# A change to a kernel

A Trainium2 kernel in raw Bass. Each change is traced through the code before it is run; then its result is given, and at the end why.

## The inputs

From the reference program:

~~~python
kernel_name = 'mk_cond_resid_d1_seqx_r2_8d1098'
_drawn_inputs = setup_inputs
def setup_inputs(seed: int=0):
    np.random.seed(seed)
    _w = jnp.asarray
    def _rec_inputs():
        import jax
        import jax.numpy as jnp
        _rk = jax.random.key(seed)
        x = -0.0003929 + 0.9999 * jax.random.normal(jax.random.fold_in(_rk, 1), (64, 128, 2048), jnp.float32)
        _lenS = 128 - jax.random.randint(jax.random.fold_in(_rk, 7), (64,), 0, max(1, 128 // 4) + 1, jnp.int32)
        _lenS2 = 128 - jax.random.randint(jax.random.fold_in(_rk, 8), (64,), 0, max(1, 128 // 4) + 1, jnp.int32)
        itok_B_8_3872 = jax.random.randint(jax.random.fold_in(_rk, 11), (64,), 8, 3873, jnp.int32)
        return (x, itok_B_8_3872)
    x, itok_B_8_3872 = _rec_inputs()
    def _L0_cond_setup():
        import math
        import jax, jax.numpy as jnp
        import numpy as np
        H, N, B, L = (128, 64, 16, 2048)
        DT_MIN, DT_MAX = (0.001, 0.1)
        def _get_kernel(log_dt, C, log_A_real, A_imag, length):
            Cc = C[..., 0] + 1j * C[..., 1]
            dt = jnp.exp(log_dt)
            A = -jnp.exp(log_A_real) + 1j * A_imag
            dtA = A * dt[:, None]
            P = dtA[:, :, None] * jnp.arange(length, dtype=jnp.float32)
            Cs = Cc * (jnp.exp(dtA) - 1.0) / A
            K = 2.0 * jnp.einsum('hn,hnl->hl', Cs, jnp.exp(P)).real
            return K
        key = jax.random.key(seed)
        ks = jax.random.split(key, 6)
        u = jax.random.normal(ks[0], (B, H, L), dtype=jnp.float32)
        length = jax.random.randint(ks[1], (B,), 0, L)
        log_dt = jax.random.uniform(ks[2], (H,), dtype=jnp.float32) * (math.log(DT_MAX) - math.log(DT_MIN)) + math.log(DT_MIN)
        C = jax.random.normal(ks[3], (H, N, 2), dtype=jnp.float32)
        log_A_real = jnp.log(0.5 * jnp.ones((H, N), dtype=jnp.float32))
        A_imag = math.pi * jnp.broadcast_to(jnp.arange(N, dtype=jnp.float32), (H, N))
        D = jax.random.normal(ks[4], (H,), dtype=jnp.float32)
        return {'u': u, 'length': length, 'log_dt': log_dt, 'C': C, 'log_A_real': log_A_real, 'A_imag': A_imag, 'D': D}
    _L0_cond_all = _L0_cond_setup()
    _L0_cond_in = {k: v for k, v in _L0_cond_all.items() if k in ('log_dt', 'C', 'log_A_real', 'A_imag', 'D')}
    del _L0_cond_all
    return {'x': x, 'itok_B_8_3872': itok_B_8_3872, 'L0_cond_log_dt': _L0_cond_in['log_dt'], 'L0_cond_C': _L0_cond_in['C'], 'L0_cond_log_A_real': _L0_cond_in['log_A_real'], 'L0_cond_A_imag': _L0_cond_in['A_imag'], 'L0_cond_D': _L0_cond_in['D']}
def setup_inputs(seed=0):
    import zlib
    import numpy as np
    out = dict(_drawn_inputs(seed))
    spreads = {'L0_cond_log_A_real': (-0.6931471824645996, 0.2)}
    factors = {}
    for name, (base, spread) in spreads.items():
        noise = np.random.default_rng([zlib.crc32(name.encode()), seed]).standard_normal(out[name].shape)
        drawn = base * np.exp(spread * noise) if base else spread * noise
        out[name] = jnp.asarray(drawn.astype(out[name].dtype))
    for name, factor in factors.items():
        out[name] = (out[name] * factor).astype(out[name].dtype)
    return out
~~~

## The kernel

This version passes the check below. Parts that the changes do not touch are left out, as marked.

~~~python
import math
from contextlib import ExitStack
import concourse.bass as bass
from concourse import mybir
ALU = mybir.AluOpType
ACT = mybir.ActivationFunctionType
F32 = mybir.dt.float32
F32R = mybir.dt.float32r
I32 = mybir.dt.int32
B, H, L, N = 64, 128, 2048, 64
P = 128
BLK = 128
CHUNK = 2 * BLK
HALF = L // 2
CPH = HALF // CHUNK
NC = 2 * CPH
SQ = 16
SLOTS = 6
GROUPS = H // SLOTS
KROW = 384
PAD = BLK - 1
POWERS = [2 ** k for k in range(11)]
NPOW = len(POWERS)
# ... lines 24 to 43 stand in the diff
        def sb(name, shape, dt=F32):
            return ctx.enter_context(nc.sbuf_tensor(name, shape, dt))
        def sem(name):
            return ctx.enter_context(nc.semaphore(name))
        krows = nc.dram_tensor("krows", [H, KROW], F32)
# ... lines 49 to 51 left out
        dall = sb("dall", [P, H])
        dsel = sb("dsel", [P, 1])
        ilen = sb("ilen", [P, 1], I32)
        flen = sb("flen", [P, 1])
        ex0 = sb("ex0", [P, 1 + N])
        wide = sb("wide", [P, 3 * NPOW * N])
# ... lines 58 to 78 stand in the diff
        xall = sb("xall", [P, SLOTS, HALF])
        xs = [xall[:, i, :] for i in range(SLOTS)]
        room = sb("room", [P, 8, NC * B])
# ... lines 82 to 92 left out
        pf = [sb("pf0", [P, 2, CHUNK]), room[:, 7].rearrange("p (a q) -> p a q", a=2)]
        fhi = [sb(f"fhi{i}", [P, CHUNK], F32R) for i in range(2)]
        flo = [sb(f"flo{i}", [P, CHUNK], F32R) for i in range(2)]
        traw = [sb(f"traw{i}", [P, CHUNK]) for i in range(2)]
        thi = [sb(f"thi{i}", [P, CHUNK], F32R) for i in range(2)]
        tlo = [sb(f"tlo{i}", [P, CHUNK], F32R) for i in range(2)]
        npn = NPOW * N
        def view(t, a=0):
            return t[:, a:a + npn].rearrange("p (k n) -> p k n", n=N)
# ... lines 102 to 110 stand in the diff
            return ctx.enter_context(nc.psum_tensor(name, [P, 512], F32))
        xt = [bank("xt_even"), bank("xt_odd")]
# ... lines 113 to 118 stand in the diff
        s_prm = sem("s_prm")
        s_ca = sem("s_ca")
        s_len = sem("s_len")
        s_pool0 = sem("s_pool0")
# ... lines 123 to 127 left out
        s_lam = sem("s_lam")
        s_ex0 = sem("s_ex0")
# ... lines 130 to 151 stand in the diff
        s_tr = sem("s_tr")
        s_et = sem("s_et")
# ... lines 154 to 168 left out
        s_ulo = sem("s_ulo")
# ... lines 170 to 173 left out
        s_elo = sem("s_elo")
        s_eod = sem("s_eod")
        s_fhi = sem("s_fhi")
        s_flo = sem("s_flo")
        s_thi = sem("s_thi")
        s_tlo = sem("s_tlo")
        s_pred = sem("s_pred")
        s_pf = sem("s_pf")
        x_v = x.rearrange("b h (m f t) -> h f b m t", f=2, t=CHUNK)
        o_v = out.rearrange("b h (m f t) -> h f b m t", f=2, t=CHUNK)
        def groups(eng, body):
            for j in range(SLOTS):
                body(0, j)
            with eng.Fori(1, GROUPS - 1) as g:
                for j in range(SLOTS):
                    body(g, j)
            for h in range((GROUPS - 1) * SLOTS, H):
                body(h // SLOTS, h % SLOTS)
# ... lines 192 to 195 left out
        def chan(g, j):
            return g * SLOTS + j
        def chunks(t):
# ... lines 199 to 232 stand in the diff
            sp.dma_start(prm[:, 0:1], log_dt.rearrange("(h a) -> h a", a=1)).then_inc(s_prm, 16)
            sp.dma_start(prm[:, 1:1 + N], log_A_real).then_inc(s_prm, 16)
            sp.dma_start(cin[:], C.rearrange("h n c -> h (n c)")).then_inc(s_ca, 16)
            sp.dma_start(aim[:], A_imag).then_inc(s_ca, 16)
            sp.dma_start(dall[:], D.rearrange("(a h) -> a h", a=1).broadcast_to([P, H])).then_inc(s_len, 16)
            for f in range(2):
                sp.dma_start(ilen[f * B:(f + 1) * B, :], length.rearrange("(b a) -> b a", a=1)).then_inc(s_len, 16)
# ... lines 240 to 243 left out
            def store(g, j, m=slice(0, CPH)):
                for f in range(2):
                    sp.dma_start(o_v[chan(g, j), f, :, m],
                                 xs[j][f * B:(f + 1) * B, :].rearrange("p (m t) -> p m t", t=CHUNK)[:, m]
                                 ).then_inc(s_out[j], 16)
# ... lines 249 to 269 stand in the diff
                if exists(g, j, 2):
                    sp.wait_ge(s_intra, h + 1)
                    load_t(*on(g, j, 2))
# ... lines 273 to 279 stand in the diff
                sp.wait_ge(s_pred, 2 * H - 1 + part)
                store(*last, slice(part * CPH // 2, (part + 1) * CPH // 2))
            for j in range(SLOTS):
                sp.wait_ge(s_out[j], 32 * len(range(j, H, SLOTS)) + (32 if j == last[1] else 0))
        @block.gpsimd
        def _(pool):
            done = [0]
            def link(ins):
                done[0] += 1
                ins.then_inc(s_gp, 1)
                pool.wait_ge(s_gp, done[0])
            link(pool.memset(zpad[:], 0.0))
            link(pool.memset(ident[:], 0.0))
            link(pool.affine_select(out=ident[:], in_=ident[:], compare_op=ALU.not_equal, fill=1.0, base=0,
# ... lines 294 to 299 stand in the diff
            c_re = cin[:].rearrange("p (n c) -> p c n", c=2)[:, 0, :]
# ... lines 301 to 307 stand in the diff
            link(pool.tensor_tensor(t3, c_im, ar, ALU.mult))
            link(pool.tensor_tensor(g_im, c_re, ai, ALU.mult))
            link(pool.tensor_tensor(g_im, g_im, t3, ALU.add))
            pool.wait_ge(s_norm, 2)
            pool.tensor_tensor(g_re, g_re, norm, ALU.mult).then_inc(s_g, 1)
            pool.tensor_tensor(g_im, g_im, norm, ALU.mult).then_inc(s_g, 1)
# ... lines 314 to 338 stand in the diff
                    pool.wait_ge(s_y, 2 * chan(g, j) - 2)
                pool.tensor_tensor(flo[j % 2][:], pf[j % 2][:, 1, ::-1], fhi[j % 2][:].bitcast(F32),
                                   ALU.subtract).then_inc(s_flo, 1)
            def t_low(g, j):
                pool.wait_ge(s_thi, chan(g, j) + 1)
                pool.tensor_tensor(tlo[j % 2][:], traw[j % 2][:, ::-1], thi[j % 2][:].bitcast(F32),
# ... lines 345 to 355 stand in the diff
                if exists(g, j, -2):
# ... lines 357 to 368 stand in the diff
        @block.scalar
        def _(act):
            def copy(dst, src):
                return act.activation(dst, src, ACT.Copy)
            def x_high(g, j):
                act.wait_ge(s_tr, 2 * chan(g, j) + 1)
                copy(uhi[j % 3][:], xt[0][:]).then_inc(s_uhi, 1)
            def x_odd(g, j):
                act.wait_ge(s_tr, 2 * chan(g, j) + 2)
                copy(uod[j % 3][:], xt[1][:]).then_inc(s_uod, 1)
            act.wait_ge(s_arg, 1)
            for k in range(1, len(POWERS[::2])):
                act.activation(arg[:, k, :], arg[:, 0, :], ACT.Copy, scale=float(POWERS[2 * k])).then_inc(s_arg, 1)
# ... lines 382 to 385 left out
            act.activation(sn.rearrange("p k n -> p (k n)"), flat, ACT.Sin)
            act.activation(sh.rearrange("p k n -> p (k n)"), flat, ACT.Sin, scale=0.5).then_inc(s_sin, 1)
# ... lines 388 to 407 stand in the diff
            def e_odd(g, j):
                copy(eod[j % 2][:], e_bank(j)[:, P:2 * P]).then_inc(s_eod, 1)
            def f_high(g, j):
                act.wait_ge(s_pf, chan(g, j) + 1)
                if exists(g, j, -2):
                    act.wait_ge(s_y, 2 * chan(g, j) - 2)
                copy(fhi[j % 2][:], pf[j % 2][:, 1, ::-1]).then_inc(s_fhi, 1)
            def t_high(g, j):
                act.wait_ge(s_t[j % 2], 16 * (chan(g, 0) // 2 + j // 2 + 1))
                copy(thi[j % 2][:], traw[j % 2][:, ::-1]).then_inc(s_thi, 1)
# ... lines 418 to 429 left out
            def z_high(g, j):
                act.wait_ge(s_states, chan(g, j) + 1)
                copy(zhi[j % 2][:, B:], vb[j % 2][:, B:NC * B]).then_inc(s_zhi, 1)
            def slot(g, j):
                here, one, two = (g, j), on(g, j, 1), on(g, j, 2)
                has0, has1, has2 = exists(g, j, 0), exists(g, j, 1), exists(g, j, 2)
                if has0:
                    turn_evens(*here)
                if has1:
# ... lines 439 to 444 stand in the diff
                if has2:
# ... lines 446 to 456 stand in the diff
            groups(act, slot)
        @block.vector
        def _(dve):
            done = [0]
            def link(ins):
                done[0] += 1
                ins.then_inc(s_dve, 1)
                dve.wait_ge(s_dve, done[0])
            def less(dst, src, high):
                return dve.tensor_tensor(dst, src, high.bitcast(F32), ALU.subtract)
            def x_low(g, j):
                dve.wait_ge(s_uhi, chan(g, j) + 1)
                less(ulo[j % 3][:], xt[0][:], uhi[j % 3][:]).then_inc(s_ulo, 1)
# ... lines 470 to 490 left out
            def combine(lo, hi):
                m, s, f, re, im, t = (v[:, lo:hi, :] for v in (mag, sh, sn, lre, lim, view(q1)))
                link(dve.scalar_tensor_tensor(out=t, in0=s, scalar=-2.0, in1=s, op0=ALU.mult, op1=ALU.mult))
                dve.tensor_tensor(im, m, f, ALU.mult)
                link(dve.tensor_tensor(t, m, t, ALU.mult))
                dve.tensor_tensor(re, m, t, ALU.add).then_inc(s_lam, 1)
# ... lines 497 to 521 left out
            def take_turns(ins):
                done[0] += 1
                ins.then_inc(s_dve, 1)
                dve.wait_ge(s_dve, done[0] - 1)
            n = len(POWERS[::2]) * N
            k, r, q, src = whole[:, 0:n], q2[:, 0:n], q3[:, 0:n], arg[:, 0:len(POWERS[::2]), :].rearrange("p k n -> p (k n)")
            for step in range(5):
                take_turns(reduced_angle(step))
                if step == 0:
                    dve.wait_ge(s_arg, len(POWERS[::2]))
# ... lines 532 to 548 stand in the diff
            l1i = lim[:, 0, :]
            dve.wait_ge(s_g, 2)
            dve.tensor_tensor(t1, l1i, g_im, ALU.mult)
            dve.tensor_tensor(t3, l1i, g_re, ALU.mult)
# ... lines 553 to 601 stand in the diff
            def choose(g, j, part):
                a = part * 512
                dve.memset(tick[:, part:part + 1], 0.0)
                dve.copy_predicated(xs[j][:, a:a + 512], mask[:, a:a + 512], yb[j % 2][part][:]).then_inc(s_pred, 1)
# ... lines 606 to 633 left out
            def slot(g, j):
                h = chan(g, j)
                here, one, two, back = (g, j), on(g, j, 1), on(g, j, 2), on(g, j, -1)
                has0, has1, has2, hasb = exists(g, j, 0), exists(g, j, 1), exists(g, j, 2), exists(g, j, -1)
# ... lines 638 to 644 left out
                if has1:
                    pairs(*one)
                if has0:
                    z_low(*here)
# ... lines 649 to 659 stand in the diff
                dve.wait_ge(s_y, 2 * H - 1 + part)
                choose((H - 1) // SLOTS, (H - 1) % SLOTS, part)
        @block.tensor
        def _(pe):
            pe.wait_ge(s_pool0, 1)
            def keep_warm(n, bank):
                for _ in range(n):
                    pe.transpose(bank[:, 0:P], ident[:], ident[:])
            def turn_x(g, j, par):
# ... lines 669 to 671 left out
                for c in range(CPH):
                    b = 2 * c + par
                    mm = pe.transpose(xt[par][:, c * P:(c + 1) * P], xs[j][:, b * BLK:(b + 1) * BLK], ident[:])
# ... lines 675 to 701 left out
            def toep_even(g, j, c):
                k, b = j % 2, slice(c * P, (c + 1) * P)
                if c == 0:
                    if exists(g, j, -1):
                        pe.wait_ge(s_tlo, chan(g, j))
                    else:
                        pe.wait_ge(s_tlo0, 1)
                    if exists(g, j, -2):
                        pe.wait_ge(s_pred, 2 * chan(g, j) - 2)
                three(y_cols(g, j, c), uhi[j % 3][:, b], ulo[j % 3][:, b], thi[k][:], tlo[k][:], c % 2 == 0, False)
            def toep_odd(g, j, c):
                k, b = j % 2, slice(c * P, (c + 1) * P)
                mm = pe.matmul(y_cols(g, j, c)[:, BLK:2 * BLK], uod[j % 3][:, b], traw[k][:, :BLK - 1:-1], start=False,
                               stop=False, skip_group_check=True)
                if c == CPH - 1:
                    mm.then_inc(s_intra, 1)
            def from_state(g, j, c):
# ... lines 719 to 722 left out
                mm = three(y_cols(g, j, c), zhi[k][:, b], zlo[k][:, b], fhi[k][:], flo[k][:], False, c % 2 == 1)
                if c % 2:
                    mm.then_inc(s_y, 1)
            def slot(g, j):
                here, one, two = (g, j), on(g, j, 1), on(g, j, 2)
                has0, has1, has2 = exists(g, j, 0), exists(g, j, 1), exists(g, j, 2)
                if has1:
                    chunk_sums(*one)
# ... lines 731 to 804 stand in the diff
_INS = ['x', 'itok_B_8_3872', 'L0_cond_log_dt', 'L0_cond_C', 'L0_cond_log_A_real', 'L0_cond_A_imag', 'L0_cond_D']
def kernel(**inputs):
# ... lines 807 to 820 left out
~~~

## The check

Each version is built for the chip and then run in the instruction-level simulator with its race detector on. The run must end, and the outputs must be finite and agree with the reference within bounds. A version can fail by a data race, a semaphore race, a deadlock, NaN or inf, wrong values, a read of memory that it has not written, or a refusal by the build. The simulator fills memory that was never written with NaN and refuses most reads of bytes that still belong to an earlier tile. The race detector takes semaphore waits and drains, with what follows from them, as order. Queue order serves between TensorE's matmuls and transposes, except in the row-tile case below; on another engine it does not order a compute instruction's write after an earlier compute instruction's read, whatever the distance. It also counts as data races, when nothing orders them, two engines on one PSUM bank and 32-partition quadrant, reads included; two matmuls from different row tiles of one tiling mode into one bank and quadrant; and two Pool instructions in which different Q7 cores both read or both write the same 16 partitions, the cores being counted from each operand's start partition. A wait on an engine's compute instruction covers its earlier compute instructions. Most reads of SBUF or PSUM bytes last written under another tensor's name are refused, padding included.

## Change 1, to the kernel above

~~~diff
--- before.py
+++ after.py
@@ -24,20 +24,19 @@
 R_POW = POWERS.index(CHUNK)
 A_POW = POWERS.index(SQ)
 EVERY = (NC - 1) * B
-XSPLIT = 40
 BANKS = 5
-STEPS = [("bsel", 8), ("bsel", 12), ("Yk", 8), ("Yk", 12), ("Y2", 8), ("Y2", 12), ("Y1", 8), ("Y1", 12),
-         ("Yk", 0), ("Yk", 4), ("bsel", 0), ("bsel", 4), ("Y1", 0), ("Y1", 4), ("Y2", 0), ("Y2", 4),
-         ("K", 0), ("K", 4), ("K", 8), ("K", 12),
-         ("B1", 8), ("B1", 12), ("B2", 8), ("B2", 12), ("B1", 0), ("B1", 4), ("B2", 0), ("B2", 4),
-         ("X1", 8), ("X1", 12), ("X2", 8), ("X2", 12), ("X1", 0), ("X1", 4), ("X2", 0), ("X2", 4), ("R", 0), ("R", 4)]
-FOR_K = [t for t, (name, _) in enumerate(STEPS) if name in ("bsel", "Yk")]
-T_K = STEPS.index(("K", 0))
-T_R = STEPS.index(("R", 0))
-T_END = len(STEPS)
-WARM_TABLES, WARM_LOOP = 32, 18
-BY_VECTOR = [STEPS.index(k) for k in [("B2", 4), ("X1", 12), ("X2", 12), ("X1", 4),
-                                          ("X2", 4), ("R", 0), ("R", 4)]]
+STEPS = [("R", 0), ("R", 1),
+         ("B1", 12), ("B2", 12), ("X1", 12), ("X2", 12), ("Y1", 12), ("Y2", 12),
+         ("B1", 8), ("B2", 8), ("X1", 8), ("X2", 8), ("Y1", 8), ("Y2", 8),
+         ("Y1", 0), ("Y1", 4), ("Y2", 0), ("Y2", 4),
+         ("B1", 0), ("B1", 4), ("X1", 0), ("X1", 4),
+         ("B2", 0), ("B2", 4), ("X2", 0), ("X2", 4)]
+T_K = len(STEPS)
+K_GROUPS = [range(0, 1), range(1, 5), range(5, 9), range(9, 13), range(13, 16)]
+SIGNED = ("X2", "Y1")
+ROWS = ("B1", "B2", "X1", "Y1")
+BY_VECTOR = [STEPS.index(k) for k in [("X1", 0), ("B2", 0), ("X2", 0)]]
+WARM = 16
 def s4d_kernel(nc, x, length, log_dt, C, log_A_real, A_imag, D, out):
     ctx = ExitStack()
     with ctx:
@@ -58,21 +57,21 @@
         em1 = sb("em1", [P, N])
         small = sb("small", [P, 7, N])
         lre_flat = sb("lre", [P, NPOW * N])
-        NY = sb("NY", [P, SQ, 3, N])
-        NR = sb("NR", [P, 3, 4, N])
+        NXY = sb("NXY", [P, SQ, 2, 3, N])
+        mag_flat = sb("mag", [P, NPOW * N])
+        NR = sb("NR", [P, 2, 3, 2, N])
+        sgn = sb("sgn", [P, 2])
         ksb = sb("ksb", [P, SQ, P])
         ident = sb("ident", [P, P])
-        W1 = sb("W1", [P, 2, SQ, H])
+        W1 = sb("W1", [P, 2, H, SQ])
         W2 = sb("W2", [P, 2, SQ, H])
-        B1 = sb("B1", [P, SQ, H])
-        B2 = sb("B2", [P, SQ, H])
-        Yk = sb("Yk", [P, H, SQ])
+        B1 = sb("B1", [P, H, SQ])
+        B2 = sb("B2", [P, H, SQ])
         q1 = sb("q1", [P, NPOW * N])
         q2 = sb("q2", [P, NPOW * N])
         q3 = sb("q3", [P, NPOW * N])
         q4 = sb("q4", [P, NPOW * N])
         RV = sb("RV", [P, 8, H])
-        bsel = sb("bsel", [P, SQ, H])
         tick = sb("tick", [P, 2])
         zpad = sb("zpad", [P, PAD])
         mask = sb("mask", [P, HALF], I32)
@@ -102,9 +101,10 @@
         arg = view(q4)
         lre = view(lre_flat[:])
         NB = room[:].rearrange("p s t -> p (s t)").rearrange("p (i c n) -> p i c n", i=SQ, n=N)
-        NX = xall[:, 3:SLOTS, :].rearrange("p s t -> p (s t)").rearrange("p (i c n) -> p i c n", i=SQ, n=N)
-        w2_flat = W2[:].rearrange("p a i h -> p (a i h)")
-        mag, sn, sh = (view(w2_flat, q * npn) for q in range(3))
+        mag = view(mag_flat[:])
+        sn, sh = (view(ksb[:].rearrange("p g t -> p (g t)"), q * npn) for q in range(2))
+        bsel = xall[:, 4:6, :].rearrange("p s t -> p (s t)").rearrange("p (h i) -> p h i", i=SQ)
+        nb_temps = [xall[:, 4 + q // 2, q % 2 * (HALF // 2):(q % 2 + 1) * (HALF // 2)] for q in range(4)]
         ang, lim = view(wide), view(wide, npn)
         whole = wide[:, 2 * npn:3 * npn]
         def bank(name):
@@ -113,6 +113,8 @@
         vb = [bank(f"v{i}") for i in range(2)]
         yb = [[bank(f"y{i}{k}") for k in range(2)] for i in range(2)]
         pro = [vb[0], vb[1], yb[0][0], yb[0][1], yb[1][0]]
+        k_banks = [vb[1], yb[0][0], yb[1][0], yb[0][1], yb[1][1]]
+        w0 = yb[1][1][:, CHUNK:CHUNK + 4 * SQ].rearrange("p (w a b) -> p w a b", w=2, a=2)
         turns = yb[1][1][:, 0:2 * 4 * N].rearrange("p (c k n) -> p c k n", c=2, n=N)
         l1r, norm, g_re, g_im, t1, t2, t3 = (small[:, i, :] for i in range(7))
         ar, ai = ex0[:, 1:1 + N], aim[:]
@@ -130,22 +132,28 @@
         s_norm = sem("s_norm")
         s_g = sem("s_g")
         s_nb = sem("s_nb")
-        s_ny = sem("s_ny")
-        s_nx = sem("s_nx")
-        s_nxp = sem("s_nxp")
+        s_nxy = sem("s_nxy")
         s_turns = sem("s_turns")
         s_tlo0 = sem("s_tlo0")
-        s_yneg = sem("s_yneg")
-        s_xneg = sem("s_xneg")
+        s_xdup = sem("s_xdup")
+        s_xydup = sem("s_xydup")
+        s_blate = sem("s_blate")
         s_bdup = sem("s_bdup")
         s_fill = [sem(f"s_fill{b}") for b in range(BANKS)]
         s_free = [sem(f"s_free{b}") for b in range(BANKS)]
         s_rot = sem("s_rot")
+        s_kfill = sem("s_kfill")
+        s_khalf = sem("s_khalf")
+        s_bsel = sem("s_bsel")
+        s_ksb = sem("s_ksb")
         s_kfin = sem("s_kfin")
+        s_w0 = sem("s_w0")
         s_xini = sem("s_xini")
         s_gpa = sem("s_gpa")
         s_kz = sem("s_kz")
-        s_kd = sem("s_kd")
+        s_kd_first = sem("s_kd_first")
+        s_kd_eight = sem("s_kd_eight")
+        s_kd_rest = sem("s_kd_rest")
         s_x = [sem(f"s_x{i}") for i in range(SLOTS)]
         s_out = [sem(f"s_out{i}") for i in range(SLOTS)]
         s_t = [sem(f"s_t{i}") for i in range(2)]
@@ -199,34 +207,47 @@
             return t[:, 0:NC * B].rearrange("p (c b) -> p c b", b=B)
         def exists(g, j, d):
             return not isinstance(g, int) or 0 <= chan(g, j) + d < H
-        def half(n):
-            return slice(SQ // 2, SQ) if n == 0 else slice(0, SQ // 2)
-        def level(eng, link, table, re, im, turn, temps, k, lo=0, hi=N):
+        def level(eng, link, table, turn, temps, k):
             m = 2 ** k
             old, new = slice(SQ - m, SQ), slice(SQ - 2 * m, SQ - m)
-            c, s = (t[:, lo:hi].unsqueeze(1).broadcast_to([P, m, hi - lo]) for t in turn)
-            rc, is_, rs, ic = (t[:, 0:(hi - lo) * m].rearrange("p (m n) -> p m n", m=m) for t in temps)
-            eng.tensor_tensor(rc, table[:, old, re, lo:hi], c, ALU.mult)
-            eng.tensor_tensor(is_, table[:, old, im, lo:hi], s, ALU.mult)
-            eng.tensor_tensor(rs, table[:, old, re, lo:hi], s, ALU.mult)
-            link(eng.tensor_tensor(ic, table[:, old, im, lo:hi], c, ALU.mult))
-            eng.tensor_tensor(table[:, new, re, lo:hi], rc, is_, ALU.subtract)
-            return eng.tensor_tensor(table[:, new, im, lo:hi], rs, ic, ALU.add)
-        def minus(eng, table, n):
-            return eng.tensor_scalar(table[:, half(n), 2, :], table[:, half(n), 0, :], -1.0, None, ALU.mult)
+            re, im, re_new, im_new = table(old, 0), table(old, 1), table(new, 0), table(new, 1)
+            rest = list(re.shape)[2:]
+            if len(rest) == 2:
+                c, s = (t.unsqueeze(1).unsqueeze(1).broadcast_to([P, m] + rest) for t in turn)
+                rc, is_, rs, ic = (t[:, 0:2 * m * N].rearrange("p (m a n) -> p m a n", m=m, a=2) for t in temps)
+            else:
+                c, s = (t.unsqueeze(1).broadcast_to([P, m] + rest) for t in turn)
+                rc, is_, rs, ic = (t[:, 0:m * N].rearrange("p (m n) -> p m n", m=m) for t in temps)
+            eng.tensor_tensor(rc, re, c, ALU.mult)
+            eng.tensor_tensor(is_, im, s, ALU.mult)
+            eng.tensor_tensor(rs, re, s, ALU.mult)
+            link(eng.tensor_tensor(ic, im, c, ALU.mult))
+            eng.tensor_tensor(re_new, rc, is_, ALU.subtract)
+            return eng.tensor_tensor(im_new, rs, ic, ALU.add)
         def filled(eng, t):
             eng.wait_ge(s_fill[t % BANKS], t // BANKS + 1)
         def four(t):
+            name, i = STEPS[t]
+            if name == "R":
+                return pro[t % BANKS][:, 0:3 * H].rearrange("p (k h) -> p k h", h=H)
+            if name in ROWS:
+                return pro[t % BANKS][:].rearrange("p (h i) -> p h i", i=4)
             return pro[t % BANKS][:].rearrange("p (i h) -> p i h", h=H)
         def place(t):
-            table, i = STEPS[t]
-            if table == "K":
-                return ksb[:, i:i + 4, :]
-            if table == "Yk":
-                return Yk[:, :, i:i + 4].rearrange("p h i -> p i h")
-            whole = {"Y1": W1[:, 1], "Y2": W2[:, 1], "X1": W1[:, 0], "X2": W2[:, 0], "B1": B1[:], "B2": B2[:],
-                     "bsel": bsel[:], "R": RV[:]}[table]
-            return whole[:, i:i + 4, :]
+            name, i = STEPS[t]
+            if name == "R":
+                return RV[:, i:6:2, :]
+            if name in ROWS:
+                return {"B1": B1[:], "B2": B2[:], "X1": W1[:, 0], "Y1": W1[:, 1]}[name][:, :, i:i + 4]
+            return W2[:, 1 if name == "Y2" else 0, i:i + 4, :]
+        def sign(t):
+            return {("R", 1): sgn[:, 1:2]}.get(STEPS[t], sgn[:, 0:1] if STEPS[t][0] in SIGNED else None)
+        def tables_placed(eng):
+            for t in range(T_K - BANKS, T_K):
+                eng.wait_ge(s_free[t % BANKS], t // BANKS + 1)
+        def k_part(k):
+            g = K_GROUPS[k]
+            return ksb[:, g[0]:g[-1] + 1, :], k_banks[k][:, 0:len(g) * P].rearrange("p (g t) -> p g t", t=P)
         block = ctx.enter_context(nc.Block())
         @block.sync
         def _(sp):
@@ -249,21 +270,31 @@
             def load_t(g, j):
                 src = bass.AP(krows.ap().tensor, chan(g, j) * KROW, [[1, P], [1, CHUNK]])
                 sp.dma_start(traw[j % 2][:], src).then_inc(s_t[j % 2], 16)
-            for j in range(3):
+            def store_k(c, g, done):
+                dst = bass.AP(krows.ap().tensor, (8 * g[0] + c) * KROW, [[SQ, SQ], [8 * KROW, len(g)], [1, SQ]])
+                sp.dma_start(dst, ksb[c * SQ:(c + 1) * SQ, g[0]:g[-1] + 1, c * SQ:(c + 1) * SQ]).then_inc(done, 16)
+            for j in range(4):
                 load_x(0, j)
             sp.wait_ge(s_pool0, 1)
             sp.dma_start(krows.ap()[:, CHUNK:CHUNK + PAD], zpad[:]).then_inc(s_kz, 16)
+            tables_placed(sp)
+            sp.wait_ge(s_nb, 3)
+            sp.dma_start(bsel[0:N], B1[0:N]).then_inc(s_bsel, 16)
+            sp.dma_start(bsel[N:P], B2[N:P]).then_inc(s_bsel, 16)
             sp.wait_ge(s_kfin, 1)
-            for c in range(8):
-                dst = bass.AP(krows.ap().tensor, c * KROW, [[SQ, SQ], [8 * KROW, SQ], [1, SQ]])
-                sp.dma_start(dst, ksb[c * SQ:(c + 1) * SQ, :, c * SQ:(c + 1) * SQ]).then_inc(s_kd, 16)
+            for c in range(2):
+                store_k(c, range(0, 1), s_kd_first)
             sp.wait_ge(s_kz, 16)
-            sp.wait_ge(s_kd, 16 * 8)
+            sp.wait_ge(s_kd_first, 16 * 2)
             for j in range(2):
                 load_t(0, j)
+            for c in range(2, 8):
+                store_k(c, range(0, 1), s_kd_eight)
+            sp.wait_ge(s_kd_eight, 16 * 6)
             def slot(g, j):
                 h = chan(g, j)
-                if exists(g, j, 3):
+                start = isinstance(g, int) and g == 0
+                if exists(g, j, 3) and not (start and j == 0):
                     if exists(g, j, -3):
                         sp.wait_ge(s_out[(j + 3) % SLOTS], 32 * on(g, j, 3)[0])
                     load_x(*on(g, j, 3))
@@ -273,7 +304,13 @@
                 if exists(g, j, -1):
                     sp.wait_ge(s_pred, 2 * h)
                     store(*on(g, j, -1))
-            filled(sp, T_END - 1)
+                if start and j == 0:
+                    sp.wait_ge(s_kfill, len(K_GROUPS))
+                    sp.wait_ge(s_kfin, 2)
+                    for c in range(8):
+                        store_k(c, range(1, SQ), s_kd_rest)
+                if start and j == SLOTS - 1:
+                    sp.wait_ge(s_kd_rest, 16 * 8)
             groups(sp, slot)
             last = ((H - 1) // SLOTS, (H - 1) % SLOTS)
             for part in range(2):
@@ -294,6 +331,10 @@
                                     pattern=[[-1, P]], channel_multiplier=1))
             link(pool.iota(mask[0:B, :], pattern=[[2 * CHUNK, CPH], [1, CHUNK]], base=0, channel_multiplier=0))
             link(pool.iota(mask[B:P, :], pattern=[[2 * CHUNK, CPH], [1, CHUNK]], base=CHUNK, channel_multiplier=0))
+            pool.memset(sgn[0:N, 0:1], 1.0)
+            pool.memset(sgn[N:P, 0:1], -1.0)
+            pool.memset(sgn[0:N, 1:2], -1.0)
+            link(pool.memset(sgn[N:P, 1:2], 1.0))
             pool.engine_nop().then_inc(s_pool0, 1)
             pool.wait_ge(s_ex0, 1)
             pool.wait_ge(s_ca, 16 * 2)
@@ -301,7 +342,8 @@
             c_im = cin[:].rearrange("p (n c) -> p c n", c=2)[:, 1, :]
             pool.tensor_tensor(t1, ar, ar, ALU.mult)
             link(pool.tensor_tensor(t2, ai, ai, ALU.mult))
-            pool.tensor_tensor(norm, t1, t2, ALU.add).then_inc(s_norm, 1)
+            link(pool.tensor_tensor(norm, t1, t2, ALU.add))
+            pool.tensor_scalar(norm, norm, 0.5, None, ALU.mult).then_inc(s_norm, 1)
             link(pool.tensor_tensor(t3, c_im, ai, ALU.mult))
             link(pool.tensor_tensor(g_re, c_re, ar, ALU.mult))
             link(pool.tensor_tensor(g_re, t3, g_re, ALU.subtract))
@@ -314,25 +356,19 @@
             pool.memset(NB[:, SQ - 1, 1, :], 1.0)
             link(pool.memset(NB[:, SQ - 1, 2, :], 0.0))
             pool.wait_ge(s_lam, 1)
-            room_x = W1[:, 0].rearrange("p i h -> p (i h)")
-            temps = [room_x[:, q * SQ // 2 * N:(q + 1) * SQ // 2 * N] for q in range(4)]
             fine = [(lre[:, k], lim[:, k]) for k in range(4)]
-            link(level(pool, link, NB, 1, 2, fine[0], temps, 0))
-            link(level(pool, link, NB, 1, 2, fine[1], temps, 1))
-            level(pool, link, NB, 1, 2, fine[2], temps, 2).then_inc(s_nb, 1)
-            pool.wait_ge(s_nb, 1)
-            level(pool, link, NB, 1, 2, fine[3], temps, 3).then_inc(s_nb, 1)
-            pool.wait_ge(s_nb, 2)
-            for n in range(2):
-                pool.tensor_copy(NB[:, half(n), 0, :], NB[:, half(n), 1, :]).then_inc(s_bdup, 1)
-                pool.tensor_copy(NB[:, half(n), 3, :], NB[:, half(n), 2, :]).then_inc(s_bdup, 1)
-            pool.wait_ge(s_nx, 1)
-            part = SQ // 2 * (N - XSPLIT)
-            temps = [wide[:, a:a + part] for a in (0, part, 2 * npn, 2 * npn + part)]
-            level(pool, link, NX, 0, 1, (lre[:, A_POW + 3], lim[:, A_POW + 3]), temps, 3, XSPLIT,
-                  N).then_inc(s_nxp, 1)
-            for t in range(T_R - BANKS, T_R):
-                pool.wait_ge(s_free[t % BANKS], t // BANKS + 1)
+            def b_table(i, c):
+                return NB[:, i, 1 + c, :]
+            link(level(pool, link, b_table, fine[0], nb_temps, 0))
+            for k in range(1, 4):
+                level(pool, link, b_table, fine[k], nb_temps, k).then_inc(s_nb, 1)
+                pool.wait_ge(s_nb, k)
+            late = slice(0, SQ // 2)
+            pool.tensor_copy(NB[:, late, 0, :], NB[:, late, 1, :]).then_inc(s_blate, 1)
+            pool.tensor_copy(NB[:, late, 3, :], NB[:, late, 2, :]).then_inc(s_blate, 1)
+            pool.wait_ge(s_nxy, 4)
+            pool.tensor_copy(NXY[:, late, 0, 2, :], NXY[:, late, 0, 0, :]).then_inc(s_xdup, 1)
+            tables_placed(pool)
             def f_low(g, j):
                 pool.wait_ge(s_fhi, chan(g, j) + 1)
                 if exists(g, j, -2):
@@ -345,11 +381,11 @@
                                    ALU.subtract).then_inc(s_tlo, 1)
             def channel(g, j):
                 h, k = chan(g, j), j % 2
-                w1 = W1[:, :, :, h].unsqueeze(3).broadcast_to([P, 2, SQ, SQ])
+                w1 = W1[:, :, h, :].unsqueeze(3).broadcast_to([P, 2, SQ, SQ])
                 w2 = W2[:, :, :, h].unsqueeze(3).broadcast_to([P, 2, SQ, SQ])
-                b1 = B1[:, :, h].unsqueeze(1).unsqueeze(1).broadcast_to([P, 2, SQ, SQ])
-                b2 = B2[:, :, h].unsqueeze(1).unsqueeze(1).broadcast_to([P, 2, SQ, SQ])
-                if exists(g, j, -1):
+                b1 = B1[:, h, :].unsqueeze(1).unsqueeze(1).broadcast_to([P, 2, SQ, SQ])
+                b2 = B2[:, h, :].unsqueeze(1).unsqueeze(1).broadcast_to([P, 2, SQ, SQ])
+                if exists(g, j, -2):
                     pool.wait_ge(s_pf, h)
                 pool.tensor_tensor(tw1[:], w1, b1, ALU.mult).then_inc(s_gpa, 1)
                 pool.tensor_tensor(tw2[:], w2, b2, ALU.mult).then_inc(s_gpa, 1)
@@ -357,12 +393,14 @@
                     f_low(*on(g, j, -2))
                     pool.wait_ge(s_et, h - 1)
                     pool.wait_ge(s_flo, h - 1)
-                pool.wait_ge(s_gpa, 2 * h + 2)
+                else:
+                    pool.wait_ge(s_pf, 1)
+                pool.wait_ge(s_gpa, 2 * h)
                 pool.tensor_tensor(pf[k][:], tw1[:].rearrange("p a b c -> p a (b c)"),
                                    tw2[:].rearrange("p a b c -> p a (b c)"), ALU.subtract).then_inc(s_pf, 1)
                 if exists(g, j, -2) and exists(g, j, -3):
                     t_low(*on(g, j, -2))
-            groups(pool, channel)
+            groups(pool, lambda g, j: channel(g, j) if exists(g, j, -1) else None)
             for h in (H - 2, H - 1):
                 f_low(h // SLOTS, h % SLOTS)
                 t_low(h // SLOTS, h % SLOTS)
@@ -388,20 +426,41 @@
             act.wait_ge(s_lam, 1)
             copy(turns[:, 0], lre[:, A_POW:A_POW + 4, :])
             copy(turns[:, 1], lim[:, A_POW:A_POW + 4, :]).then_inc(s_turns, 1)
-            copy(NX[:, SQ - 1, 0, :], lre[:, 0, :])
-            copy(NX[:, SQ - 1, 1, :], lim[:, 0, :]).then_inc(s_xini, 1)
+            copy(NXY[:, SQ - 1, 0, 0, :], lre[:, 0, :])
+            copy(NXY[:, SQ - 1, 0, 1, :], lim[:, 0, :]).then_inc(s_xini, 1)
+            for c, part in enumerate((lre, lim)):
+                copy(NR[:, c], part[:, R_POW:, :].unsqueeze(2).broadcast_to([P, 3, 2, N])).then_inc(s_rot, 1)
+            act.wait_ge(s_pool0, 1)
             def take(first, last):
-                for t in range(first, last + 1):
+                for t in range(STEPS.index(first), STEPS.index(last) + 1):
                     if t not in BY_VECTOR:
                         filled(act, t)
-                        copy(place(t), four(t)).then_inc(s_free[t % BANKS], 1)
-            take(0, STEPS.index(("Y1", 4)))
-            act.wait_ge(s_lam, 2)
-            take(STEPS.index(("Y2", 0)), T_R - 1)
-            copy(NR[:, :, 0, :], lre[:, R_POW:, :]).then_inc(s_rot, 1)
-            copy(NR[:, :, 1, :], lre[:, R_POW:, :]).then_inc(s_rot, 1)
-            act.activation(NR[:, :, 2, :], lim[:, R_POW:, :], ACT.Copy, scale=-1.0).then_inc(s_rot, 1)
-            copy(NR[:, :, 3, :], lim[:, R_POW:, :]).then_inc(s_rot, 1)
+                        if sign(t) is None:
+                            copy(place(t), four(t)).then_inc(s_free[t % BANKS], 1)
+                        else:
+                            act.activation(place(t), four(t), ACT.Copy, scale=sign(t)).then_inc(s_free[t % BANKS], 1)
+            def double_b(i):
+                copy(NB[:, i, 0::3, :], NB[:, i, 1:3, :]).then_inc(s_bdup, 1)
+            def double_xy(i, table):
+                copy(NXY[:, i, table, 2, :], NXY[:, i, table, 0, :]).then_inc(s_xydup, 1)
+            take(("R", 0), ("R", 1))
+            for k, i in enumerate((12, 8)):
+                four_i = slice(i, i + 4)
+                act.wait_ge(s_nb, k + 1)
+                double_b(four_i)
+                take(("B1", i), ("B2", i))
+                act.wait_ge(s_nxy, k + 1)
+                double_xy(four_i, slice(0, 2))
+                take(("X1", i), ("Y2", i))
+            act.wait_ge(s_nxy, 3)
+            double_xy(slice(0, SQ // 2), 1)
+            take(("Y1", 0), STEPS[T_K - 1])
+            tables_placed(act)
+            copy(w0[:, 0], W1[:, :, 0, :])
+            copy(w0[:, 1], W2[:, :, :, 0]).then_inc(s_w0, 1)
+            def k_copy(k):
+                act.wait_ge(s_kfill, k + 1)
+                copy(*k_part(k)).then_inc(s_ksb, 1)
             def e_high(g, j):
                 act.wait_ge(s_et, chan(g, j) + 1)
                 copy(ehi[j % 2][:], e_bank(j)[:, 0:P]).then_inc(s_ehi, 1)
@@ -439,6 +498,9 @@
                     f_high(*one)
                     turn_odds(*one)
                     if has0:
+                        if not exists(g, j, -1):
+                            k_copy(3)
+                            k_copy(4)
                         t_high(*one)
                 if has0:
                     z_high(*here)
@@ -446,11 +508,14 @@
                     x_high(*two)
                     e_high(*two)
                     e_odd(*two)
+                if has1 and not has0:
+                    k_copy(1)
+                    k_copy(2)
+                    t_high(*one)
                 if has1:
                     turn_pairs(*one)
                 if has2:
                     x_odd(*two)
-            t_high(0, 0)
             e_high(0, 0)
             e_odd(0, 0)
             slot(-1, SLOTS - 1)
@@ -532,17 +597,20 @@
                 take_turns(reduced(step, k, r, src))
             link(dve.tensor_scalar(flat, flat, 3.1415925, -3.1415925, ALU.min, ALU.max))
             dve.engine_nop().then_inc(s_ang, 1)
-            x_low(0, 0)
             series(q, k, r, k)
             dve.wait_ge(s_norm, 1)
-            dve.reciprocal(norm, norm)
+            dve.reciprocal(norm, norm).then_inc(s_norm, 1)
             link(times_two_k(mag[:, 0:NPOW:2, :], q.rearrange("p (k n) -> p k n", n=N),
                              k.rearrange("p (k n) -> p k n", n=N)))
-            dve.tensor_scalar(norm, norm, 2.0, None, ALU.mult).then_inc(s_norm, 1)
             link(dve.tensor_tensor(mag[:, 1:NPOW:2, :], mag[:, 0:NPOW - 1:2, :], mag[:, 0:NPOW - 1:2, :], ALU.mult))
             dve.wait_ge(s_sin, 1)
-            combine(0, R_POW)
+            combine(0, NPOW)
+            dve.wait_ge(s_len, 48)
+            dve.wait_ge(s_pool0, 1)
+            dve.tensor_copy(flen[:], ilen[:])
+            dve.tensor_reduce(dsel[:], ident[:, SQ - 1:P:SQ], mybir.AxisListType.X, ALU.add)
             link(dve.tensor_tensor(q[:, 0:N], q[:, 0:N], k[:, 0:N], ALU.mult))
+            dve.tensor_scalar(dall[:], dall[:], 1.0, dsel[:, 0:1], ALU.add, ALU.mult)
             link(dve.scalar_tensor_tensor(out=em1[:], in0=k[:, 0:N], scalar=-1.0, in1=q[:, 0:N],
                                           op0=ALU.add, op1=ALU.add))
             dve.wait_ge(s_lam, 1)
@@ -553,49 +621,64 @@
             link(dve.tensor_tensor(l1r, em1[:], q1[:, 0:N], ALU.add))
             dve.tensor_tensor(t2, l1r, g_re, ALU.mult)
             link(dve.tensor_tensor(l1r, l1r, g_im, ALU.mult))
-            dve.tensor_tensor(NY[:, SQ - 1, 1, :], t2, t1, ALU.add)
-            link(dve.tensor_tensor(NY[:, SQ - 1, 0, :], t3, l1r, ALU.subtract))
+            dve.tensor_tensor(NXY[:, SQ - 1, 1, 0, :], t2, t1, ALU.add)
+            dve.tensor_tensor(NXY[:, SQ - 1, 1, 1, :], t3, l1r, ALU.subtract)
+            x_low(0, 0)
             dve.wait_ge(s_turns, 1)
             dve.wait_ge(s_uod, 1)
             temps = [xt[0], q2, xt[1], q4]
             coarse = [(turns[:, 0, k], turns[:, 1, k]) for k in range(4)]
-            link(level(dve, link, NY, 1, 0, coarse[0], temps, 0))
-            link(level(dve, link, NY, 1, 0, coarse[1], temps, 1))
-            level(dve, link, NY, 1, 0, coarse[2], temps, 2).then_inc(s_ny, 1)
-            dve.wait_ge(s_ny, 1)
-            minus(dve, NY, 0).then_inc(s_yneg, 1)
-            level(dve, link, NY, 1, 0, coarse[3], temps, 3).then_inc(s_ny, 1)
-            dve.wait_ge(s_ny, 2)
-            minus(dve, NY, 1).then_inc(s_yneg, 1)
-            combine(R_POW, NPOW)
+            def both(i, c):
+                return NXY[:, i, :, c, :]
+            def y_table(i, c):
+                return NXY[:, i, 1, c, :]
+            def x_table(i, c):
+                return NXY[:, i, 0, c, :]
             dve.wait_ge(s_xini, 1)
-            link(level(dve, link, NX, 0, 1, coarse[0], temps, 0))
-            link(level(dve, link, NX, 0, 1, coarse[1], temps, 1))
-            level(dve, link, NX, 0, 1, coarse[2], temps, 2).then_inc(s_nx, 1)
-            dve.wait_ge(s_nx, 1)
-            minus(dve, NX, 0).then_inc(s_xneg, 1)
-            level(dve, link, NX, 0, 1, coarse[3], temps, 3, 0, XSPLIT).then_inc(s_nx, 1)
-            dve.wait_ge(s_nx, 2)
-            dve.wait_ge(s_nxp, 1)
-            minus(dve, NX, 1).then_inc(s_xneg, 1)
-            dve.wait_ge(s_len, 48)
-            dve.wait_ge(s_pool0, 1)
-            dve.tensor_copy(flen[:], ilen[:])
-            link(dve.tensor_reduce(dsel[:], ident[:, SQ - 1:P:SQ], mybir.AxisListType.X, ALU.add))
-            link(dve.tensor_scalar(dall[:], dall[:], 1.0, dsel[:, 0:1], ALU.add, ALU.mult))
-            k0 = ksb[:].rearrange("p g (c i) -> p g c i", i=SQ)[:, :, :, SQ - 1]
-            for t in range(T_K, T_K + 4):
-                dve.wait_ge(s_free[t % BANKS], t // BANKS + 1)
-            dve.tensor_tensor(k0, k0, dall[:].rearrange("p (g c) -> p g c", c=8), ALU.add).then_inc(s_kfin, 1)
+            dve.wait_ge(s_ulo, 1)
+            link(level(dve, link, both, coarse[0], temps, 0))
+            level(dve, link, both, coarse[1], temps, 1).then_inc(s_nxy, 1)
+            dve.wait_ge(s_nxy, 1)
+            level(dve, link, both, coarse[2], temps, 2).then_inc(s_nxy, 1)
+            dve.wait_ge(s_nxy, 2)
+            level(dve, link, y_table, coarse[3], temps, 3).then_inc(s_nxy, 1)
+            dve.wait_ge(s_nxy, 3)
+            level(dve, link, x_table, coarse[3], temps, 3).then_inc(s_nxy, 1)
             for t in BY_VECTOR:
                 filled(dve, t)
-                dve.tensor_copy(place(t), four(t)).then_inc(s_free[t % BANKS], 1)
+                if sign(t) is None:
+                    dve.tensor_copy(place(t), four(t)).then_inc(s_free[t % BANKS], 1)
+                else:
+                    dve.tensor_scalar(place(t), four(t), sign(t), None, ALU.mult).then_inc(s_free[t % BANKS], 1)
+            def k_first(g):
+                return (ksb[:, g, :].rearrange("p g (c i) -> p g c i", i=SQ)[:, :, :, SQ - 1],
+                        dall[:].rearrange("p (g c) -> p g c", c=8)[:, g, :])
+            def add_d(g):
+                k0, d = k_first(g)
+                dve.tensor_tensor(k0, k0, d, ALU.add).then_inc(s_kfin, 1)
+            dve.wait_ge(s_kfill, 1)
+            link(dve.tensor_copy(*k_part(0)))
+            add_d(slice(0, 1))
+            pair = [P, 2, SQ, SQ]
+            w1, w2 = (w0[:, q].unsqueeze(3).broadcast_to(pair) for q in range(2))
+            b1, b2 = (b[:, 0, :].unsqueeze(1).unsqueeze(1).broadcast_to(pair) for b in (B1, B2))
+            prod1, prod2 = (t[:, 0:2 * CHUNK].rearrange("p (a b c) -> p a b c", a=2, b=SQ) for t in (xt[0], q2))
+            dve.wait_ge(s_w0, 1)
+            tables_placed(dve)
+            dve.tensor_tensor(prod1, w1, b1, ALU.mult)
+            link(dve.tensor_tensor(prod2, w2, b2, ALU.mult))
+            dve.tensor_tensor(pf[0][:], prod1.rearrange("p a b c -> p a (b c)"),
+                              prod2.rearrange("p a b c -> p a (b c)"), ALU.subtract).then_inc(s_pf, 1)
+            def masked(n):
+                part = mask[:, n * 512:(n + 1) * 512]
+                link(dve.tensor_scalar(part, part, flen[:, 0:1], None, ALU.is_lt))
             for k in range(2):
                 dve.memset(zhi[k][:, 0:B].bitcast(F32), 0.0)
                 dve.memset(zlo[k][:, 0:B].bitcast(F32), 0.0)
-            dve.wait_ge(s_thi, 1)
-            less(tlo[0][:], traw[0][:, ::-1], thi[0][:]).then_inc(s_tlo0, 1)
-            link(dve.tensor_scalar(mask[:], mask[:], flen[:, 0:1], None, ALU.is_lt))
+            masked(0)
+            def t_low_first():
+                dve.wait_ge(s_thi, 1)
+                less(tlo[0][:], traw[0][:, ::-1], thi[0][:]).then_inc(s_tlo0, 1)
             def e_low(g, j):
                 dve.wait_ge(s_eod, chan(g, j) + 1)
                 less(elo[j % 2][:], e_bank(j)[:, 0:P], ehi[j % 2][:]).then_inc(s_elo, 1)
@@ -649,11 +732,15 @@
                 if has2:
                     x_low(*two)
                     e_low(*two)
+                if has1 and not has0:
+                    t_low_first()
                 if has1:
                     fours(*one)
+                if has0 and not exists(g, j, -1):
+                    dve.wait_ge(s_ksb, len(K_GROUPS) - 1)
+                    add_d(slice(1, SQ))
             e_low(0, 0)
-            for t in range(T_R, T_END):
-                dve.wait_ge(s_free[t % BANKS], t // BANKS + 1)
+            masked(1)
             slot(-1, SLOTS - 1)
             groups(dve, slot)
             for part in range(2):
@@ -731,74 +818,90 @@
                 if has2:
                     turn_x(*two, 0)
                     turn_x(*two, 1)
-                if has0 and exists(g, j, -1):
+                first = has0 and not exists(g, j, -1)
+                if first:
+                    pe.wait_ge(s_elo, 2)
+                    pe.wait_ge(s_eod, 2)
+                    k_rest(3)
+                    k_rest(4)
+                    pe.wait_ge(s_ksb, 1)
+                if has0:
                     for c in range(2):
                         toep_even(*here, c)
                         toep_odd(*here, c)
                 if has2:
+                    if first:
+                        pe.wait_ge(s_ksb, 4)
                     turn_e(*two)
+                    if not has0:
+                        k_rest(1)
+                        k_rest(2)
                 if has0:
                     for c in range(2, CPH):
                         toep_even(*here, c)
                         toep_odd(*here, c)
                     for c in range(CPH):
                         from_state(*here, c)
-            natural = {"Y1": (NY, 1), "Yk": (NY, 1), "Y2": (NY, 0), "X1": (NX, 0), "X2": (NX, 1), "B1": (NB, 0),
-                       "B2": (NB, 2), "bsel": (NB, 1)}
+            def source(t, r):
+                name, i = STEPS[t]
+                if name == "R":
+                    return NR[:, i, r]
+                if name in ("B1", "B2"):
+                    a = 0 if name == "B1" else 2
+                    return NB[:, i + r, a:a + 2, :]
+                a = 0 if name in ("X1", "Y1") else 1
+                return NXY[:, i + r, 0 if name[0] == "X" else 1, a:a + 2]
             def turn(first, last):
-                for t in range(first, last + 1):
-                    name, i = STEPS[t]
+                for t in range(STEPS.index(first), STEPS.index(last) + 1):
                     if t >= BANKS:
                         pe.wait_ge(s_free[t % BANKS], t // BANKS)
-                    for r in range(4):
-                        if name == "R":
-                            n = min(i + r, 5)
-                            src = NR[:, n // 2, 2 * (n % 2):2 * (n % 2) + 2, :]
-                        else:
-                            table, plane = natural[name]
-                            src = table[:, i + r, plane:plane + 2, :]
-                        mm = pe.transpose(pro[t % BANKS][:, r * P:(r + 1) * P], src.rearrange("p c n -> p (c n)"),
-                                          ident[:])
+                    for r in range(3 if STEPS[t][0] == "R" else 4):
+                        dst = pro[t % BANKS][:, r * P:(r + 1) * P]
+                        if STEPS[t][0] in ROWS:
+                            dst = pro[t % BANKS][:, r:512:4]
+                        mm = pe.transpose(dst, source(t, r).rearrange("p c n -> p (c n)"), ident[:])
                     mm.then_inc(s_fill[t % BANKS], 1)
+            def yk(rows, g):
+                return W1[rows, 1, 8 * g:8 * g + 8, :].rearrange("p c i -> p (c i)")
+            def bk(table, rows, g):
+                return table[rows, 8 * g:8 * g + 8, :].rearrange("p c i -> p (c i)")
+            def k_first():
+                o = k_banks[0][:, 0:P]
+                re, im = slice(0, N), slice(N, P)
+                pe.matmul(o, yk(re, 0), bk(B1, re, 0), start=True, stop=False, skip_group_check=True).then_inc(s_khalf, 1)
+                pe.wait_ge(s_khalf, 1)
+                pe.matmul(o, yk(im, 0), bk(B2, im, 0), start=False, stop=True, skip_group_check=True).then_inc(s_kfill, 1)
+            def k_rest(k):
+                pe.wait_ge(s_bsel, 32)
+                every = slice(0, P)
+                for n, g in enumerate(K_GROUPS[k]):
+                    mm = pe.matmul(k_banks[k][:, n * P:(n + 1) * P], yk(every, g), bk(bsel, every, g), start=True, stop=True)
+                mm.then_inc(s_kfill, 1)
             turn_x(0, 0, 0)
             turn_x(0, 0, 1)
-            pe.wait_ge(s_lam, 1)
-            keep_warm(WARM_TABLES, pro[BANKS - 1])
-            pe.wait_ge(s_nb, 1)
-            turn(0, 1)
-            pe.wait_ge(s_yneg, 1)
-            turn(2, 7)
-            pe.wait_ge(s_yneg, 2)
-            turn(8, 9)
-            pe.wait_ge(s_nb, 2)
-            turn(10, 15)
-            for t in FOR_K:
-                pe.wait_ge(s_free[t % BANKS], t // BANKS + 1)
-            for g in range(H // 8):
-                t = T_K + g // 4
-                if g % 4 == 0:
-                    pe.wait_ge(s_free[t % BANKS], t // BANKS)
-                mm = pe.matmul(pro[t % BANKS][:, (g % 4) * P:(g % 4 + 1) * P],
-                               Yk[:, 8 * g:8 * g + 8, :].rearrange("p c i -> p (c i)"),
-                               bsel[:, :, 8 * g:8 * g + 8].rearrange("p i c -> p c i"), start=True, stop=True)
-                if g % 4 == 3:
-                    mm.then_inc(s_fill[t % BANKS], 1)
+            pe.wait_ge(s_rot, 2)
+            turn(("R", 0), ("R", 1))
+            keep_warm(WARM, pro[BANKS - 1])
+            pe.wait_ge(s_bdup, 1)
+            turn(("B1", 12), ("B2", 12))
+            pe.wait_ge(s_xydup, 1)
+            turn(("X1", 12), ("Y2", 12))
             pe.wait_ge(s_bdup, 2)
-            turn(T_K + 4, T_K + 7)
-            pe.wait_ge(s_bdup, 4)
-            turn(T_K + 8, T_K + 11)
-            pe.wait_ge(s_xneg, 1)
-            turn(T_K + 12, T_K + 15)
-            pe.wait_ge(s_xneg, 2)
-            turn(T_K + 16, T_R - 1)
-            pe.wait_ge(s_rot, 4)
-            turn(T_R, T_END - 1)
-            for t in range(T_END - BANKS, T_END):
-                pe.wait_ge(s_free[t % BANKS], t // BANKS + 1)
-            keep_warm(WARM_LOOP, vb[1])
-            for c in range(2):
-                toep_even(0, 0, c)
-                toep_odd(0, 0, c)
+            turn(("B1", 8), ("B2", 8))
+            pe.wait_ge(s_xydup, 2)
+            turn(("X1", 8), ("Y2", 8))
+            pe.wait_ge(s_xydup, 3)
+            turn(("Y1", 0), ("Y2", 4))
+            pe.wait_ge(s_blate, 1)
+            turn(("B1", 0), ("B1", 4))
+            pe.wait_ge(s_nxy, 4)
+            turn(("X1", 0), ("X1", 4))
+            pe.wait_ge(s_blate, 2)
+            turn(("B2", 0), ("B2", 4))
+            pe.wait_ge(s_xdup, 1)
+            turn(("X2", 0), ("X2", 4))
+            tables_placed(pe)
+            k_first()
             turn_e(0, 0)
             slot(-1, SLOTS - 1)
             groups(pe, slot)
~~~

### Trace

1. The diff, in order.
 - Constants: 26 STEPS, `T_K`, `K_GROUPS`, `SIGNED`, `ROWS`, `BY_VECTOR`.
 - Buffers: NXY replaces NY/NX. `mag` is its own tensor, `sn`/`sh` move into `ksb`, `bsel` and `nb_temps` into `xall` slots 4-5. B1, B2, W1 become (h, i), Yk goes, `sgn` is new.
 - PSUM: `k_banks`, `w0` in `yb[1][1]`. New semaphores throughout.
 - `level`, `place`, `four`, `sign`, `tables_placed`, `k_part`.
 - SP: fourth x prefetch, bsel DMAs, K rows stored in three parts.
 - Pool: `sgn`, norm halved, B tables, copies, channel 0 skipped.
 - Scalar: duplications, `take`, `w0`, `k_copy`.
 - Vector: one `combine`, joint X/Y levels, channel 0's pf, split mask.
 - TensorE: `source`, strided transposes, `k_first`, `k_rest`, toep of channel 0 moved into slot (0,0).

2. Space. NXY is 16·2·3·64·4 = 24576 B against NY's 12288. mag adds 2816 and sgn little. Yk and bsel give back 16384. NR stays 3072. The total shrinks.

3. Is the algebra kept? Old Y1 used planes (re, -im); new Y1 takes planes 0,1 = (re, im) scaled by `sgn[:,0:1]` = (+,-). Y2 = planes 1,2 = (im, re), as before. X1 = (re, im). X2 = (im, re) with (+,-) gives (im, -re), as before. B1 = planes 0,1 of NB = (re, re), B2 = (im, im). R step 1 scales (im, im) by (-,+) into RV rows 1,3,5. `bsel[0:N] = B1`, `bsel[N:P] = B2` gives (re, im). Norm: 1/(0.5·s) = 2/s. All equal.

4. Level shapes. Joint m=4 uses 2·4·64 = 512 columns, a full `xt` bank. m=8 on one table uses 512; `nb_temps` pieces are 512 wide. Vector inputs: `re` is SBUF with `turns` in PSUM; `rc` (xt) with `is_` (q2): one PSUM input each, which is the Trainium skill's PSUM limit. Rows 15 → 14 → 12-13 → 8-11 → 0-7: s_nxy 1 covers 12-15, 2 covers 8-11, 3 Y 0-7, 4 X 0-7. s_nb 1, 2, 3 match likewise.

5. NXY row 15 lost its `link`. Is it read unordered? `x_low(0, 0)` follows and increments s_ulo; `dve.wait_ge(s_ulo, 1)` precedes the first level, and a wait covers earlier instructions. It also frees xt[0], and `s_uod` frees xt[1]. Closed.

6. Bank counts. `tables_placed` waits for t=21..25: banks 1-4 at 5, bank 0 at 6. Bank 0 has t=0,5,10,15,20,25, six increments. t=20, 22, 24 come from Vector and fill t+5 waits for free t, so counts are ordered. Scalar takes the others in STEPS order, TensorE issues in the same order, and each source wait (s_rot, s_bdup, s_xydup, s_blate, s_nxy, s_xdup) precedes its turn. No cycle.

7. dsel and dall. `tensor_reduce` into dsel is followed by a `link` on the next product, so dall's scale is ordered. s_len 48 = 16 + 32, and ident is behind s_pool0.

8. `ksb` aliases sn/sh (1408 of 2048 words). Last reads are in `combine`; group 0 is written much later by Vector itself with links between, and Scalar writes after s_kfill 2, which follows Vector's chain.

9. bsel over nb_temps: SP waits `s_nb, 3` and all tables before the DMAs. `k_rest` waits s_bsel 32. The next writer is load_x for channel 4 in slot (0,1), after `sp.wait_ge(s_kfill, 5)` in slot (0,0). Channel 3's load goes to slot 3, which nothing aliases now, and its later load is skipped once.

10. `k_first`: rows 0-63, then 64-127 into vb[1] are different row tiles of one bank. `pe.wait_ge(s_khalf, 1)` stands between, so no collision. The first has start=True on all 128 columns, the second accumulates.

11. `w0` occupies columns 256-319 of yb[1][1], where `turns` lived. Scalar writes after `tables_placed(act)`, whose Vector increments follow the last level. Vector waits s_w0 before reading. Later TensorE writers (turn_e, k_rest(4)) come after `turn_e(0, 0)`, which needs pf[0] and so presumably waits s_pf 1; its lines are left out. The same wait protects prod1 in xt[0] from `turn_x(0,1)` and vb[1] from chunk_sums of channel 1.

12. K counts. TensorE fills k0, k1, k2 (slot -1), then k3, k4 (slot 0,0): s_kfill 1..5, and `k_copy(k)` waits k+1 in the same order. `s_ksb` 1 means yb[0][0] is free before toep c=0,1; 4 frees yb[0][1] before c=2,3. Waits s_elo 2 and s_eod 2 protect the E banks before k3, k4.

13. Deadlock at the start? Scalar in slot -1: f_high(0), turn_odds(0), x_high(1), e_high(1), e_odd(1), k_copy 1,2, t_high(0), turn_pairs(0), x_odd(1). TensorE reaches k_rest(1) after turn_e(1), needing Pool's pf[1], which waits s_pf 1 and s_gpa 2. Vector's `t_low_first` waits s_thi 1, after k_copy 2. In slot (0,0) k_copy 3,4 need only earlier products; Vector waits s_ksb 4, then increments s_kfin to 2; SP, already past s_intra 1, proceeds. No cycle is seen.

14. s_pf and s_gpa. Channel 0 comes from Vector (s_pf 1), and Pool waits for it before incrementing to 2. Channel 2 waits s_pf 2 and s_gpa 4 = 2h. Middle channel 60 waits s_pf 60 and s_gpa 120; last, 127, s_gpa 254 after 127 pairs. Exact.

15. K rows. Rows 0,1 are stored before load_t 0,1 (s_kd_first 32), rows 2-7 before the slots, the rest (128) by the end of slot (0,5); the first later row, 8, is loaded in slot (1,0). Disjoint rows otherwise. The final part of the mask is linked before the slots.

16. Operands. The strided transpose `r:512:4` is fp32 with 128 columns; `activation` takes a [P,1] scale, which the Trainium skill allows. The sgn memsets start at partitions 0 and 64, touch disjoint bytes and are linked. tw1 and tw2 storage is left out and cannot be tested against q2.

17. No fault was established. The riskiest new access is channel 0's product through xt[0] and w0, closed by s_pf 1. The forecast is a pass, with residual risk in unprinted aliases and waits.

Verdict before the run: it passes the check (chance of passing: 77 in 100).

### Result

The version passed the check. It also gave the right result on a Trainium2 chip.

## Why change 1 passed

A near version failed with a data race:

~~~text
PsumBankConflict: PSUM bank conflict (core 0): PE WRITE(v1) and the earlier PE WRITE(v1) both use PSUM bank 3, partitions 0-31, and nothing orders them: the earlier instruction is PE instruction #127 and engine PE is only synchronized with PE instructions through #126. PSUM collision: two Tensor Engine matmuls from different row tiles (stationary operands at SBUF partitions 0 and 64, tiling mode 64x128) write the same PSUM bank quadrant (partitions 0-127 and 0-127) without ordering. The PE array runs different row tiles of one tiling mode concurrently; on trn2 this is NRT error 1004 (PSUM_COLLISION) at 4 or more fp32 columns per matmul and silently wrong sums at 1-2 columns.
[cut]
~~~

From that version to this one (the hunks that bear on the fault; 7 others are left out):

~~~diff
--- before.py
+++ after.py
@@ -31,7 +31,6 @@
          ("Y1", 0), ("Y1", 4), ("Y2", 0), ("Y2", 4),
          ("B1", 0), ("B1", 4), ("X1", 0), ("X1", 4),
-         ("B2", 0), ("B2", 4), ("X2", 0), ("X2", 4),
-         ("K", 0), ("K", 1), ("K", 2), ("K", 3)]
-T_K = STEPS.index(("K", 0))
+         ("B2", 0), ("B2", 4), ("X2", 0), ("X2", 4)]
+T_K = len(STEPS)
 K_GROUPS = [range(0, 1), range(1, 5), range(5, 9), range(9, 13), range(13, 16)]
 SIGNED = ("X2", "Y1")
@@ -105,4 +104,5 @@
         mag = view(mag_flat[:])
         sn, sh = (view(ksb[:].rearrange("p g t -> p (g t)"), q * npn) for q in range(2))
+        bsel = xall[:, 4:6, :].rearrange("p s t -> p (s t)").rearrange("p (h i) -> p h i", i=SQ)
         nb_temps = [xall[:, 4 + q // 2, q % 2 * (HALF // 2):(q % 2 + 1) * (HALF // 2)] for q in range(4)]
         ang, lim = view(wide), view(wide, npn)
@@ -114,5 +114,5 @@
         yb = [[bank(f"y{i}{k}") for k in range(2)] for i in range(2)]
         pro = [vb[0], vb[1], yb[0][0], yb[0][1], yb[1][0]]
-        k_banks = [pro[(T_K + k) % BANKS] for k in range(4)] + [yb[1][1]]
+        k_banks = [vb[1], yb[0][0], yb[1][0], yb[0][1], yb[1][1]]
         w0 = yb[1][1][:, CHUNK:CHUNK + 4 * SQ].rearrange("p (w a b) -> p w a b", w=2, a=2)
         turns = yb[1][1][:, 0:2 * 4 * N].rearrange("p (c k n) -> p c k n", c=2, n=N)
@@ -144,4 +144,6 @@
         s_rot = sem("s_rot")
         s_kfill = sem("s_kfill")
+        s_khalf = sem("s_khalf")
+        s_bsel = sem("s_bsel")
         s_ksb = sem("s_ksb")
         s_kfin = sem("s_kfin")
@@ -276,4 +278,8 @@
             sp.wait_ge(s_pool0, 1)
             sp.dma_start(krows.ap()[:, CHUNK:CHUNK + PAD], zpad[:]).then_inc(s_kz, 16)
+            tables_placed(sp)
+            sp.wait_ge(s_nb, 3)
+            sp.dma_start(bsel[0:N], B1[0:N]).then_inc(s_bsel, 16)
+            sp.dma_start(bsel[N:P], B2[N:P]).then_inc(s_bsel, 16)
             sp.wait_ge(s_kfin, 1)
             for c in range(2):
@@ -850,16 +862,19 @@
                         mm = pe.transpose(dst, source(t, r).rearrange("p c n -> p (c n)"), ident[:])
                     mm.then_inc(s_fill[t % BANKS], 1)
-            def k_products(k):
-                if k < 4:
-                    t = T_K + k
-                    pe.wait_ge(s_free[t % BANKS], t // BANKS)
-                if k == 4:
-                    pe.wait_ge(s_elo, 1)
-                    pe.wait_ge(s_eod, 1)
+            def yk(rows, g):
+                return W1[rows, 1, 8 * g:8 * g + 8, :].rearrange("p c i -> p (c i)")
+            def bk(table, rows, g):
+                return table[rows, 8 * g:8 * g + 8, :].rearrange("p c i -> p (c i)")
+            def k_first():
+                o = k_banks[0][:, 0:P]
+                re, im = slice(0, N), slice(N, P)
+                pe.matmul(o, yk(re, 0), bk(B1, re, 0), start=True, stop=False, skip_group_check=True).then_inc(s_khalf, 1)
+                pe.wait_ge(s_khalf, 1)
+                pe.matmul(o, yk(im, 0), bk(B2, im, 0), start=False, stop=True, skip_group_check=True).then_inc(s_kfill, 1)
+            def k_rest(k):
+                pe.wait_ge(s_bsel, 32)
+                every = slice(0, P)
                 for n, g in enumerate(K_GROUPS[k]):
-                    o = k_banks[k][:, n * P:(n + 1) * P]
-                    for rows, b in ((slice(0, N), B1), (slice(N, P), B2)):
-                        mm = pe.matmul(o, W1[rows, 1, 8 * g:8 * g + 8, :].rearrange("p c i -> p (c i)"), b[rows, 8 * g:8 * g + 8, :].rearrange("p c i -> p (c i)"),
-                                       start=b is B1, stop=b is B2, skip_group_check=True)
+                    mm = pe.matmul(k_banks[k][:, n * P:(n + 1) * P], yk(every, g), bk(bsel, every, g), start=True, stop=True)
                 mm.then_inc(s_kfill, 1)
             turn_x(0, 0, 0)
@@ -887,6 +902,5 @@
             turn(("X2", 0), ("X2", 4))
             tables_placed(pe)
-            for k in range(3):
-                k_products(k)
+            k_first()
             turn_e(0, 0)
             slot(-1, SLOTS - 1)
~~~

The easiest place to break was channel group 0's K product. Its real half uses stationary rows 0-63 and its imaginary half rows 64-127, two different row tiles, and both go to `k_banks[0]`, which is `vb[1]`. `k_first` keeps them apart: the first matmul ends in `.then_inc(s_khalf, 1)` and `pe.wait_ge(s_khalf, 1)` stands before the second.

The near version's `k_products` issued the B1 and B2 matmuls back to back into the same `o`. There `T_K` was 26, and 26 mod 5 = 1 gives `pro[1]`, again `vb[1]`. The message names v1, start partitions 0 and 64, tiling mode 64x128, and PE synchronized only through #126 when #127 is the earlier write. The pair is likely the two halves of `k_products(0)`.

The other fifteen groups avoid the split. SP builds `bsel` from `B1[0:N]` and `B2[N:P]`, `k_rest` waits `s_bsel` 32, and each product is one matmul over all 128 rows.

The deciding rule is in the message and in the Trainium skill's PSUM page: different row tiles may not write one bank and quadrant at the same time. Queue order between TensorE instructions does not cover that case.

The trace in hindsight. Step 10 decided it: it named the two row tiles and the `s_khalf` wait.

Step 12 says "TensorE fills k0, k1, k2 (slot -1)". `k_first()` fills k0 before `turn_e(0, 0)` and before that slot; only k1 and k2 are filled inside it. The semaphore order 1 to 5 is unaffected. The other counts recompute correctly.

Step 11 rests on the left-out body of `turn_e`, step 12 on the left-out E bank and y column mapping, and step 16 leaves the storage of tw1 and tw2 open. For this build, the checker's pass settles those doubts on order and aliasing, and the chip gave the right result.

To carry over. When a change splits a contraction into matmuls on partition halves that accumulate in one PSUM bank, check for a wait or an explicit drain between the halves, or for one full-height matmul instead, since TensorE queue order does not protect different row tiles of one tiling mode in one bank and quadrant.
